# A change to a kernel

A Trainium2 kernel in Tile. Each change is traced through the code before it is run; then its result is given, and at the end why.

## The inputs

The reference program's inputs, by name, type and shape:

~~~text
x: float32 [4, 512, 512]
fside_BxS2xS2_0: float32 [4, 512, 512]
ctx_1024: float32 [4, 512, 256]
L0_attn_in_proj_weight: float32 [2048, 512]
L0_attn_conv1d_weight: float32 [1024, 1, 4]
L0_attn_x_proj_weight: float32 [160, 1024]
L0_attn_dt_proj_weight: float32 [1024, 128]
L0_attn_dt_proj_bias: float32 [1024]
L0_attn_A_log: float32 [1024, 16]
L0_attn_D: float32 [1024]
L0_attn_out_proj_weight: float32 [512, 1024]
L0_ffn_gate_w: float32 [16, 512]
L0_ffn_w1: float32 [16, 128, 512]
L0_ffn_w2: float32 [16, 512, 128]
L0_ffn_w3: float32 [16, 128, 512]
L0_ffn_ws_gate: float32 [512, 512]
L0_ffn_ws_up: float32 [512, 512]
L0_ffn_ws_down: float32 [512, 512]
L0_ffn_shared_gate_w: float32 [1, 512]
~~~

## The kernel

This version passes the check below. Parts that the changes do not touch are left out, as marked.

~~~python
from contextlib import ExitStack, contextmanager
import concourse.bass as bass
import concourse.tile as tile
from concourse import mybir
from concourse.masks import make_identity
from concourse._compat import with_exitstack
F32 = mybir.dt.float32
BF16 = mybir.dt.bfloat16
F16 = mybir.dt.float16
U32 = mybir.dt.uint32
I32 = mybir.dt.int32
AF = mybir.ActivationFunctionType
# ... lines 13 to 16 left out
P = 128
B = 4
L = 512
DM = 512
NT = L // P
NK = DM // P
DI = 1024
NC = DI // P
DS = 16
# ... lines 26 to 30 left out
NQC = P // CH
NG = DS // NJ
NP = 2
NU = NG * NQC // NP
UNITS = [(g + i, p) for g in range(0, NG, 2) for p in range(NQC // NP) for i in range(2)]
GROUPS = [(0, 2), (2, 2)]
# ... lines 37 to 39 left out
PE, ACT, POOL, SP = "PE", "Activation", "Pool", "SP"
STOP = 1e30
I2 = 256
E = 16
# ... lines 44 to 53 left out
        self.names, self.held, self.depth = [], {}, 2
# ... lines 55 to 60 left out
        self.held[name_of(t)] = pool, name
# ... lines 62 to 82 left out
        after = list(step(j))
# ... lines 84 to 98 left out
class Pace:
# ... lines 100 to 152 left out
    def update(self):
        ins = self.nc.cur_bb.bb.instructions
        while self.seen < len(ins):
# ... lines 156 to 170 left out
    def clear(self, wait, late=0):
        self.update()
        now = self.engine["DVE"] + late
        on = engines_in(wait) or {"DVE"}
# ... lines 175 to 186 left out
def following(b, c, n):
    return (b, c + n) if c + n < NC else (b + 1, c + n - NC)
class Steps:
# ... lines 190 to 192 left out
    def go(self):
        if not self.over:
            self.written += 1
            self.wait = next(self.gen, self)
            self.over = self.wait is self
            if self.over:
                self.wait = None
    def go_if_clear(self, due=0):
        if not self.over and self.pace.clear(self.wait, max(0, due - self.written) * LATE):
            self.go()
class Kernel:
    def __init__(self, ctx, tc, args):
# ... lines 205 to 211 left out
        self.us = ctx.enter_context(tc.tile_pool(name="us", bufs=NB_U))
# ... lines 213 to 228 left out
        T = B * NT
        self.junk = const.tile([P, DM], BF16, name="junk")
        self.idf = const.tile([P, T, 2], F32, name="idf")
        self.topw = const.tile([P, T, 2], F32, name="topw")
        self.amw = const.tile([P, B, NK + I2 // P], F32, name="amw")
        self.x1 = self.dram.tile([T, P, DM], F32, name="x1")
        self.x2 = self.dram.tile([T, P, DM], F32, name="x2")
        self.x3 = self.dram.tile([T, P, DM], F32, name="x3")
# ... lines 237 to 240 left out
        self.gz_d = self.dram.tile([B * NC, P, L], F32, name="gz_d")
        self.rows_d = self.dram.tile([B, 2 * DS, L], F32, name="rows_d")
        self.state = {b: {"u": [], "rep": {}, "bc": {}, "da": {}, "bu": {}, "h": {}} for b in range(B)}
        self.done = set()
# ... lines 245 to 345 left out
    def u_tile(self, b, c):
# ... lines 347 to 351 left out
        self.state[b]["u"].append(t)
        return t
    def front(self, b):
        nc, sb, st = self.nc, self.fsb, self.state[b]
# ... lines 356 to 398 left out
        yield PE, A.free, lambda: "dt" not in self.state[b - 1]
# ... lines 400 to 410 left out
        rows = sb.tile([2 * DS, L], F32, name="rows", bufs=1)
        nc.scalar.copy(rows, pbc[: 2 * DS])
        A.done(pbc)
        yield SP, rows
        nc.sync.dma_start(self.rows_d[b], rows)
        self.done.add(("rows", b))
    def first_front(self, sb, bank):
        nc, st = self.nc, self.state[0]
# ... lines 419 to 428 left out
        pairs = [(b, self.fsideT[b], 0, k) for b in range(B) for k in (0, 2)]
        pairs += [(b, self.ctxwT[b], NK, 0) for b in range(B)]
        each = -(-len(pairs) // NC)
        held = {}
        def columns(c):
            for i in range(c * each, min((c + 1) * each, len(pairs))):
                b, w, _, k = pairs[i]
                held[i] = self.sb.tile([P, NP, L], F32, name="h", bufs=5)
# ... lines 437 to 458 left out
        late = NC // 2
        def sums(c):
            self.x_proj_of(st, pdt, 0, c)
            if c < late:
# ... lines 463 to 468 left out
        some = self.small.tile([P, 1], F32, name="some", bufs=1)
        nc.scalar.activation(some, self.half[:, 0:1], AF.Exp)
        for c in range(late, NC):
            self.x_proj_of(st, pbc[: 2 * DS], 1, c)
        st["dt"] = self.sb.tile([P, L], F32, name="dt", bufs=1)
        nc.scalar.copy(st["dt"], pdt)
        bank.done(pdt)
        rows = sb.tile([2 * DS, L], F32, name="rows", bufs=1)
        nc.scalar.copy(rows, pbc[: 2 * DS])
        bank.done(pbc)
        nc.sync.dma_start(self.rows_d[0], rows)
        self.done.add(("rows", 0))
        for g in range(2):
            self.scan_bc(0, g)
    def first_gates(self, sb):
        nc = self.nc
        G = self.bank
        pz = {}
        def product(c):
            pz[c] = self.in_proj(0, G, self.xnT0, NC + c)
            return pz[c]
        def gate(c):
            if c + 4 < NC:
                self.load_win(0, sb, NC + c + 4)
            pz[c, "g"] = sb.tile([P, L], F32, name="gz0", bufs=3)
            nc.scalar.activation(pz[c, "g"], pz[c], AF.Tanh, scale=0.5)
            return pz[c, "g"]
        def gated(c):
            self.swish(pz[c, "g"], pz[c, "g"], pz[c])
            G.done(pz[c])
            return pz[c, "g"]
        def store(c):
            nc.sync.dma_start(self.gz_d[c], pz[c, "g"])
            self.done.add(("gate", 0, c))
        yield from G.staged(range(NC), product, gate, gated, store, freed=2)
        self.first.close()
    def scan_bc(self, b, g):
        assert ("rows", b) in self.done
        for s in range(2):
            t = self.sb.tile([P, L], F32, name=f"bc{s}{g}", bufs=1)
            src = self.rows_d[b, s * DS : (s + 1) * DS, :].rearrange("(j g) l -> g j l", j=NJ)[g]
            self.nc.sync.dma_start(t, src.unsqueeze(0).to_broadcast([CH, NJ, L]))
            self.state[b]["bc"][s, g] = t
    def delta(self, b, c):
        nc, sb, st = self.nc, self.sb, self.state[b]
        Z = self.bank
        first = (b, c) == (0, 0)
        ew, EW = (nc.vector, None) if first else (nc.gpsimd, POOL)
        yield PE, Z.free, lambda: "dt" in st and all(k >= (b, c) or x.over for k, x in self.deltas.items())
        pd = Z.take([P, L])
        nc.tensor.matmul(pd, self.wdt_sb[:, c * P : (c + 1) * P], st["dt"], start=True, stop=True)
        if c == NC - 1:
# ... lines 521 to 531 stand in the diff
        Z.done(pd)
        yield ACT
        nc.scalar.activation(e, e, AF.Exp, scale=-1.0)
        nc.scalar.activation(w, e, AF.Copy, bias=1.0)
        yield ACT
        if first:
            nc.vector.tensor_scalar_add(du, w, -1.0)
        else:
            nc.scalar.activation(du, w, AF.Copy, bias=-1.0)
# ... lines 541 to 551 stand in the diff
        ew.memset(delta[:, 0:1], STOP)
    def spread(self, b, c, p):
        st = self.state[b]
        rep = self.sb.tile([P, NP, 2, L], F32, name="rep", bufs=3)
        for i in range(NP):
            q = p * NP + i
            self.nc.sync.dma_start(
# ... lines 559 to 565 stand in the diff
        da = self.pscan.tile([P, NP, L], F32, name="da", bufs=2)
# ... lines 567 to 575 stand in the diff
        buf = st["bu"].pop((c, n)).rearrange("p j l -> p (j l)")
        self.nc.vector.tensor_tensor_scan(daf, daf, buf, 0.0, ALU.mult, ALU.add)
    def unit_out(self, b, c, n):
        st = self.state[b]
        g, p = UNITS[n]
        h = self.sb.tile([P, NP, L], F32, name="h", bufs=5)
        self.nc.vector.tensor_mul(h, st["da"].pop((c, n)), st["bc"][1, g].unsqueeze(1).to_broadcast([P, NP, L]))
        st["h"][c, g, p] = h
    def state_sums(self, b, c, g0):
        nc, st = self.nc, self.state[b]
        if g0 == 0:
            st["py"] = self.pscan.tile([P, L], F32, name="py", bufs=1)
            nc.tensor.matmul(st["py"], self.skips.pop((b, c)), st["u"][c], start=True, stop=False)
        py = st["py"]
        for g in range(g0, g0 + 2):
            for q in range(NQC):
                nc.tensor.matmul(
                    py[q * CH : (q + 1) * CH, :],
                    self.sel,
                    st["h"][c, g, q // NP][:, q % NP, :],
                    start=False,
                    stop=(g == NG - 1),
                )
    def skip(self, b, c):
        if b < B:
            self.skips[b, c] = t = self.sb.tile([P, P], F32, name="skip", bufs=2)
            self.nc.sync.dma_start(t, self.skipw[c])
    def gate(self, b, c):
        st = self.state[b]
        assert ("gate", b, c) in self.done
        st["gz"] = self.sb.tile([P, L], F32, name="gzl", bufs=1)
        self.nc.sync.dma_start(st["gz"], self.gz_d[b * NC + c])
    def gated(self, b, c):
        st = self.state[b]
        self.nc.vector.scalar_tensor_tensor(st["u"][c], st["py"], 0.5, st["gz"], ALU.mult, ALU.mult)
        self.done.add(("gated", b, c))
    def back(self, b, G):
        nc, tc, st = self.nc, self.tc, self.state[b]
        ew = nc.gpsimd if b < B - 1 else nc.vector
        EW = POOL if b < B - 1 else None
        group = max(i for i, (first, _) in enumerate(GROUPS) if first <= b)
        r0 = (b - GROUPS[group][0]) * L
        with ExitStack() as outer:
            keep = outer.enter_context(tc.tile_pool(name=f"keep{b}", bufs=1, reuse_waits="tile", side="right"))
            xn = keep.tile([P, NT, DM], F32, name="xn")
            with tc.tile_pool(name=f"out{b}", bufs=2, reuse_waits="tile", side="right") as sb:
                wout = self.wout_last
                if b < B - 1:
                    both = sb.tile([P, NC, DM], F32, name="wout", bufs=1)
                    wout = [both[:, c, :] for c in range(NC)]
                    for c in range(NC):
# ... lines 627 to 629 left out
                xr, po = {}, {}
                def load(t):
                    xr[t] = sb.tile([P, DM], F32, name="xr", bufs=4)
                    nc.sync.dma_start(xr[t], self.x[b, t * P : (t + 1) * P, :])
# ... lines 634 to 644 left out
                def added(t):
                    nc.vector.tensor_add(xr[t], xr[t], po[t])
                    G.done(po[t])
                    return xr[t]
                def store(t):
                    nc.sync.dma_start(self.x1[b * NT + t], xr[t])
                def scaled(t, scale):
                    self.ln_scaled(xn[:, t, :], xr[t], scale)
# ... lines 653 to 656 left out
                if b == B - 1:
# ... lines 658 to 662 left out
                ln = self.ln_stages(xr.get, scaled, b == B - 1)
                yield from G.staged(range(NT), product, added, ln[0], store, *ln[1:])
                self.done.add(("out_proj", b))
                if b == B - 2:
# ... lines 667 to 671 left out
            with tc.tile_pool(name=f"quant{b}", bufs=2, reuse_waits="tile", side="right") as sb:
                def load(t):
                    nc.sync.dma_start(xr[:, t, :], self.x1[b * NT + t])
                def add(t):
                    ew.tensor_add(xr[:, t, :], xr[:, t, :], xn[:, t, :])
                    return xr
                def keep_sum(t):
                    nc.sync.dma_start(self.x2[b * NT + t], xr[:, t, :])
                    return ln[0](t)
                def scaled(t, scale):
                    self.ln_scaled(xn[:, t, :], xr[:, t, :], scale)
# ... lines 683 to 690 left out
                yield xn, EW
                for t in range(NT):
                    ew.tensor_mul(xn[:, t, :I2], xn[:, t, :I2], xn[:, t, I2:])
                    if t % 2:
                        yield xn, EW
                if b == B - 1:
                    self.shared_weights()
                yield from self.quant_linear(sb, G, ew, xn, self.ctxwT[b], I2, self.amw[:, b, NK:])
                xr = sb.tile([P, NT, DM], F32, name="xr2", tag="w", bufs=1)
                for t in range(NT):
                    load(t)
                yield xr, EW
                ln = self.ln_stages(lambda t: xr[:, t, :], scaled, b == B - 1)
# ... lines 704 to 710 left out
    def quant_linear(self, sb, G, ew, x, wT, width, ramw):
        nc, small = self.nc, self.small
        EW = POOL if ew is nc.gpsimd else None
# ... lines 714 to 756 left out
        ps = {}
# ... lines 758 to 775 left out
        def row_of(cols):
            pr = G.take([P, 4, P])
            for j in range(4):
                nc.tensor.matmul(
                    pr[:, j, :], cols[:, j : j + 1].to_broadcast([P, P]), self.ident, start=True, stop=True
# ... lines 781 to 822 left out
        yield from G.staged(range(4), w_rows, w_largest)
        yield wsc, EW
        yield from scale(ew, wsc, rwsc)
        if not alone:
            yield ACT, rwsc, G.free
            drs = diagonal(rs, "drs", "xqT")
        lines = []
        def x_rows_or_line(i):
            if i % 3 != 2:
                return x_rows(i - i // 3)
            lines.append(row_of(rwsc if i == 2 else wsc))
            return lines[-1]
        def x_largest_or_none(i):
            return x_largest(i - i // 3) if i % 3 != 2 else lines[i // 3]
        def x_magic_or_kept(i):
            if i % 3 != 2:
                x_magic(i - i // 3)
            else:
                lines[i // 3] = kept(lines[i // 3], f"{'wsc' if i // 3 else 'rwsc'}_row")
        if alone:
            yield from G.staged(range(NT + 2), x_rows_or_line, x_largest_or_none, x_magic_or_kept, freed=2)
        else:
            for cols, name in (rwsc, "rwsc_row"), (wsc, "wsc_row"):
                lines.append(row_of(cols))
                yield ACT, lines[-1]
                lines[-1] = kept(lines[-1], name)
            yield PE, drs
            yield from G.staged(range(NT), x_rows, x_largest, x_magic, freed=2)
        rwsc_row, wsc_row = lines
        xqT = sb.tile([P, NK, L], BF16, name="xqT", tag="xqT", bufs=1)[:, :nk, :]
        rounded = staged(range(nk), w_scaled, w_magic, w_integer)
        for wait in staged(range(NT), x_integer, x_turned, nothing, x_kept, bank=G):
            yield wait, next(rounded, None)
        for wait in rounded:
            yield wait
        def product(t):
            ps[t] = G.take([P, DM])
            for k in range(nk):
                nc.tensor.matmul(
                    ps[t], xqT[:, k, t * P : (t + 1) * P], wqT[:, k, :], start=(k == 0), stop=(k == nk - 1)
                )
            return ps[t]
        def out(t):
            nc.vector.scalar_tensor_tensor(x[:, t, :], ps[t], xsc[:, t : t + 1], wsc_row, ALU.mult, ALU.mult)
            G.done(ps[t])
        yield PE, wqT, xqT
        yield from G.staged(range(NT), product, out)
    def moe_front(self, b, G, xn):
        nc, tc = self.nc, self.tc
        with tc.tile_pool(name=f"moe{b}", bufs=2, reuse_waits="tile", side="right") as sb:
            xnT = sb.tile([P, NK, L], F32, name="xnT3", bufs=1)
# ... lines 874 to 880 stand in the diff
                self.transposes(ps[t], xn[:, t, :], NK)
                return ps[t]
            def turned(t):
                nc.scalar.copy(xnT[:, :, t * P : (t + 1) * P], ps[t])
                G.done(ps[t])
            def weights(e):
                if e < NE - E and e not in ws:
                    ws[e] = sb.tile([P, W2], F32, name="ws13")
                    nc.sync.dma_start(ws[e], self.wexp[(E + e) * P : (E + e + 1) * P, :W2])
            for e in range(len(ws) + 2):
                weights(e)
            yield PE, xn
            yield from G.staged(range(NT), turn, turned)
            for e in range(NE - E):
                nc.sync.dma_start(w2[:, e, :], self.wexp[(E + e) * P : (E + e + 1) * P, W2:])
            sg = yield from self.route(sb, G, b, xnT, self.gate_sb)
            hs = {}
            def up(e):
                ps[e] = G.take([P, L])
                for k in range(NK):
                    o = (2 * k + 1) * P
                    nc.tensor.matmul(ps[e], ws[e][:, o : o + P], xnT[:, k, :], start=(k == 0), stop=(k == NK - 1))
                weights(e + 2)
                return ps[e]
            def gate_of(e):
                ps[e, "g"] = G.take([P, L])
                for k in range(NK):
                    o = 2 * k * P
                    nc.tensor.matmul(
                        ps[e, "g"], ws[e][:, o : o + P], xnT[:, k, :], start=(k == 0), stop=(k == NK - 1)
                    )
                return ps[e, "g"]
            def silu(e):
                hs[e] = xn[:, e, :]
                nc.scalar.activation(hs[e], ps[e, "g"], AF.Tanh, scale=0.5)
                return hs[e]
            def swish(e):
                self.swish(hs[e], hs[e], ps[e, "g"])
                G.done(ps[e, "g"])
            def times(e):
                nc.vector.scalar_tensor_tensor(hs[e], hs[e], 0.5, ps[e], ALU.mult, ALU.mult)
                G.done(ps[e])
                return hs[e]
            yield from staged(range(NE - E), gate_of, silu, swish, up, times, every=2, bank=G)
            def down(t):
                ps[t] = G.take([P, DM])
                for e, h in hs.items():
                    nc.tensor.matmul(
                        ps[t], h[:, t * P : (t + 1) * P], w2[:, e, :], start=(e == 0), stop=(e == NE - E - 1)
                    )
                return ps[t], xr[t]
            def add(t):
                nc.vector.scalar_tensor_tensor(xr[t], ps[t], sg[:, t : t + 1], xr[t], ALU.mult, ALU.add)
                G.done(ps[t])
                return xr[t]
            def store(t):
                nc.sync.dma_start(self.x3[b * NT + t], xr[t])
            for t in range(NT):
                load(t)
            yield PE, xn
            yield from G.staged(range(NT), down, add, store)
        self.done.add(("moe", b))
    def route(self, sb, G, b, xnT, gate):
        nc = self.nc
        yield PE, xnT, gate, G.free
        pl = G.take([P, NT, P])
        for t in range(NT):
            for k in range(NK):
                nc.tensor.matmul(
                    pl[:, t, : E + 1],
                    xnT[:, k, t * P : (t + 1) * P],
                    gate[:, k, :],
                    start=(k == 0),
                    stop=(k == NK - 1),
                )
        yield pl
        lg = pl[:, :, : E + 1]
        m = sb.tile([P, NT], F32, name="rt_m")
        nc.vector.tensor_reduce(m, lg[:, :, :E], AX.X, ALU.max, negate=True)
        p = sb.tile([P, NT, E + 1], F32, name="rt_p")
        nc.vector.tensor_add(p[:, :, :E], lg[:, :, :E], m.unsqueeze(2).to_broadcast([P, NT, E]))
        nc.vector.tensor_scalar(p[:, :, E], lg[:, :, E], -1.0, 80.0, ALU.mult, ALU.min)
        yield ACT, p
        nc.scalar.activation(lg, p, AF.Exp)
        yield pl
        sg = sb.tile([P, NT], F32, name="sg")
        nc.vector.tensor_scalar_add(sg, lg[:, :, E], 1.0)
        nc.vector.reciprocal(sg, sg)
        nc.vector.tensor_reduce(m, lg[:, :, :E], AX.X, ALU.add)
        nc.vector.reciprocal(m, m)
        nc.vector.tensor_mul(p[:, :, :E], lg[:, :, :E], m.unsqueeze(2).to_broadcast([P, NT, E]))
        G.done(pl)
        top = sb.tile([P, NT, 8], F32, name="rt_top")
        idx = sb.tile([P, NT, 8], U32, name="rt_idx")
        for t in range(NT):
            nc.vector.max(top[:, t, :], p[:, t, :E])
            nc.vector.max_index(idx[:, t, :], top[:, t, :], p[:, t, :E])
            if t % 2:
                yield
        nc.vector.tensor_copy(self.idf[:, b * NT : (b + 1) * NT, :], idx[:, :, 0:2])
        nc.vector.tensor_reduce(m, top[:, :, 0:2], AX.X, ALU.add)
        nc.vector.reciprocal(m, m)
        yield POOL, m
        nc.gpsimd.tensor_mul(
            self.topw[:, b * NT : (b + 1) * NT, :], top[:, :, 0:2], m.unsqueeze(2).to_broadcast([P, NT, 2])
        )
        self.done.add(("route", b))
        return sg
    def experts(self, sb, group, bank, ahead):
        nc = self.nc
        first, n = GROUPS[group]
        T, t0 = n * NT, first * NT
        NS = 2 * T + E - 1
        if sb is self.last:
            fixed = self.sort_fixed(sb, group)
        yield lambda: ("route", first + n - 1) in self.done
        if sb is not self.last:
            fixed = self.sort_fixed(sb, group)
            yield fixed
        place = lambda: (self.last, 8) if self.last else (sb, ahead)
        pos = sb.tile([P, T, 2], U32, name=f"pos{group}", bufs=1)
        tok = sb.tile([P, NS], U32, name=f"tok{group}", bufs=1)
        wrow = sb.tile([P, NS], U32, name=f"wrow{group}", bufs=1)
        count = sb.tile([1, 1], I32, name=f"count{group}", bufs=1)
        ws = {}
        def weights(s):
            ws[s] = place()[0].tile([P, W2 + DM], F32, name="wx")
            nc.gpsimd.indirect_dma_start(
                out=ws[s],
                out_offset=None,
                in_=self.wexp,
                in_offset=bass.IndirectOffsetOnAxis(ap=wrow[:, s : s + 1], axis=0),
                bounds_check=E * P - 1,
                oob_is_err=False,
            )
        yield from self.sort(sb, bank, group, fixed, pos, tok, wrow, count, lambda: [weights(s) for s in range(ahead)], min(ahead, 3))
        y_d = self.y_d[group]
        xr = {}
        def fetch(t):
            xr[t] = self.us.tile([P, DM], F32, name="xr4", tag="u")
            nc.sync.dma_start(xr[t], self.x3[t0 + t])
        def some():
            if sb is self.last and not xr and {("sums", 0), ("moe", B - 1)} <= self.done:
                for t in range(T):
                    fetch(t)
        yield from self.expert_tiles(group, place, bank, NS, tok, ws, count, weights, some, self.xn_d[group], y_d)
        self.done.add(("tiles", group))
        yield lambda: ("moe", first + n - 1) in self.done and ("begun", len(GROUPS) - 1) in self.done
        ys = {}
        def load(t):
            if t not in xr:
# ... lines 1032 to 1044 left out
            return *ys[t], xr[t]
        def add(t):
            for i in range(2):
                nc.vector.scalar_tensor_tensor(
                    xr[t], ys[t][i], self.topw[:, t0 + t, i : i + 1], xr[t], ALU.mult, ALU.add
                )
            return xr[t]
        def store(t):
            b, r = divmod(t0 + t, NT)
            nc.sync.dma_start(self.out[b, r * P : (r + 1) * P, :], xr[t])
        yield from staged(range(T), load, *[nothing] * (6 if sb is self.last else 3), add, store)
        self.done.add(("sums", group))
    def sort_fixed(self, sb, group):
        nc = self.nc
        T = GROUPS[group][1] * NT
        NS = 2 * T + E - 1
        def iota(name, pattern, base, mult):
            n = 1
            for _, size in pattern:
                n *= size
            t = sb.tile([P, n], F32, name=name, bufs=1)
            nc.gpsimd.iota(
                t, pattern=pattern, base=base, channel_multiplier=mult, allow_small_or_imprecise_dtypes=True
            )
            return t
        iota_e = iota("iota_e", [[1, E]], 0, 0)
        iota_p = iota("iota_p", [[1, P]], 0, 0)
        iota_s = iota("iota_s", [[1, NS]], 0, 0)
        tokf = iota("tokf", [[P, T]], 0, 1)
        lane = iota("lane", [[0, 1]], 0, 1)
        lower = sb.tile([P, P], F32, name="lower", bufs=1)
        nc.gpsimd.memset(lower, 1.0)
        nc.gpsimd.affine_select(lower, lower, [[1, P]], ALU.is_gt, 0.0, base=0, channel_multiplier=-1)
        ones = sb.tile([P, P], F32, name="ones", bufs=1)
        nc.gpsimd.memset(ones, 1.0)
        keep = sb.tile([P, E, T], F32, name="keep", bufs=1)
        nc.gpsimd.memset(keep, 1.0)
        nc.gpsimd.memset(keep[:, :, 0:1], 0.0)
        return iota_e, iota_p, iota_s, tokf, lane, lower, ones, keep
    def sort(self, sb, G, group, fixed, pos, tok, wrow, count, first_weights, few):
        nc = self.nc
        first, n = GROUPS[group]
        T, t0 = n * NT, first * NT
        NS = 2 * T + E - 1
        iota_e, iota_p, iota_s, tokf, lane, lower, ones, keep = fixed
        mk = [sb.tile([P, T, E], F32, name=f"mk{i}", bufs=1) for i in range(2)]
        for i in range(2):
            nc.vector.tensor_tensor(
                mk[i],
                iota_e.unsqueeze(1).to_broadcast([P, T, E]),
                self.idf[:, t0 : t0 + T, i : i + 1].to_broadcast([P, T, E]),
                ALU.is_equal,
            )
        both = sb.tile([P, T, E], F32, name="both", bufs=1)
        nc.vector.tensor_add(both, mk[0], mk[1])
        yield both, G.free
        flat = both.rearrange("p t e -> p (t e)")
        pr = G.take([P, 2, T, E])
        nc.tensor.matmul(pr[:, 0].rearrange("p t e -> p (t e)"), lower, flat, start=True, stop=True)
        nc.tensor.matmul(pr[:, 1].rearrange("p t e -> p (t e)"), ones, flat, start=True, stop=True)
        yield pr
        early = sb.tile([P, T, E], F32, name="early", bufs=1)
        nc.vector.tensor_copy(early, pr[:, 0])
        tot = sb.tile([P, E, T], F32, name="tot", tag="both", bufs=1)
        nc.vector.tensor_copy(tot, pr[:, 1].rearrange("p t e -> p e t"))
        G.done(pr)
        run = sb.tile([P, E, T], F32, name="run", bufs=1)
        nc.vector.tensor_tensor_scan(
            run.rearrange("p e t -> p (e t)"),
            keep.rearrange("p e t -> p (e t)"),
            tot.rearrange("p e t -> p (e t)"),
            0.0,
            ALU.mult,
            ALU.add,
        )
        yield
        n = sb.tile([P, E], F32, name="n_tiles", bufs=1)
        nc.vector.tensor_scalar(n, run[:, :, T - 1], (P - 1) / 2.0, 1.0 / P, ALU.add, ALU.mult)
        nc.vector.tensor_scalar(n, n, MAGIC, -MAGIC, ALU.add, ALU.add)
        end = sb.tile([P, E], F32, name="end", bufs=1)
        nc.vector.tensor_tensor_scan(end, ones[:, :E], n, 0.0, ALU.mult, ALU.add)
        nc.vector.tensor_copy(count, end[0:1, E - 1 :])
        first = sb.tile([P, E], F32, name="first", bufs=1)
        nc.vector.tensor_sub(first, end, n)
        nc.vector.tensor_scalar_mul(first, first, float(P))
        past = sb.tile([P, NS, E], F32, name="past", tag="wx")
        nc.vector.tensor_tensor(
            past,
            iota_s.unsqueeze(2).to_broadcast([P, NS, E]),
            end.unsqueeze(1).to_broadcast([P, NS, E]),
            ALU.is_ge,
        )
        ex = sb.tile([P, NS], F32, name="ex", bufs=1)
        nc.vector.tensor_reduce(ex, past, AX.X, ALU.add)
        nc.vector.tensor_scalar(ex, ex, float(P), lane, ALU.mult, ALU.add)
        nc.vector.tensor_copy(wrow, ex)
        none = sb.tile([P, NS], F32, name="none", bufs=1)
        nc.vector.tensor_scalar(none, ex, float(E * P), float(T * P), ALU.is_ge, ALU.mult)
        yield wrow, POOL, lambda: group == 0 or ("tiles", group - 1) in self.done
        first_weights()
        yield
        nc.vector.tensor_sub(run, run, tot)
        nc.vector.tensor_add(run, run, first.unsqueeze(2).to_broadcast([P, E, T]))
        nc.vector.tensor_add(early, early, run.rearrange("p e t -> p t e"))
        posf = sb.tile([P, T, 2], F32, name="posf", bufs=1)
        for i in range(2):
            nc.vector.tensor_mul(mk[i], mk[i], early)
            nc.vector.tensor_reduce(posf[:, :, i], mk[i], AX.X, ALU.add)
        nc.vector.tensor_copy(pos, posf)
        sl = sb.tile([P, T, 2], F32, name="sl", bufs=1)
        nc.vector.tensor_scalar(sl, posf, -(P - 1) / 2.0, 1.0 / P, ALU.add, ALU.mult)
        nc.vector.tensor_scalar(sl, sl, MAGIC, -MAGIC, ALU.add, ALU.add)
        rm = sb.tile([P, T, 2], F32, name="rm", bufs=1)
        nc.vector.scalar_tensor_tensor(rm, sl, -float(P), posf, ALU.mult, ALU.add)
        yield G.free
        pk = G.take([P, NS])
        for t in range(0, T, 2):
            at_r = sb.tile([P, 2, 2, P], F16, name="at_r", tag="xT", bufs=few)
            nc.vector.tensor_tensor(
                at_r,
                iota_p.rearrange("p (a b q) -> p a b q", a=1, b=1).to_broadcast([P, 2, 2, P]),
                rm[:, t : t + 2, :].unsqueeze(3).to_broadcast([P, 2, 2, P]),
# ... lines 1167 to 1169 left out
            nc.vector.tensor_tensor(
                at_s,
                iota_s.rearrange("p (a b q) -> p a b q", a=1, b=1).to_broadcast([P, 2, 2, NS]),
                sl[:, t : t + 2, :].unsqueeze(3).to_broadcast([P, 2, 2, NS]),
                ALU.is_equal,
            )
            nc.vector.tensor_mul(
                at_s,
                at_s,
                tokf[:, t : t + 2].rearrange("p (a b q) -> p a b q", b=1, q=1).to_broadcast([P, 2, 2, NS]),
            )
            for j in range(2):
                for i in range(2):
                    nc.tensor.matmul(
                        pk, at_r[:, j, i, :], at_s[:, j, i, :], start=(t + j + i == 0), stop=(t + j == T - 1 and i == 1)
# ... lines 1185 to 1190 left out
    def expert_tiles(self, group, place, bank, NS, tok, ws, count, weights, some, xn_d, y_d):
        nc = self.nc
        xs, rows = {}, xn_d.shape[0]
        sure, likely = 2 * rows // P, 2 * rows // P + E // 2
        counts = {}
        @contextmanager
        def part(s, engine, out=None, n=1):
# ... lines 1198 to 1205 left out
            if s < likely:
                with real.Else():
                    some = self.identb.unsqueeze(1).to_broadcast([P, n, P])
# ... lines 1209 to 1214 left out
        def load(s):
            xs[s] = place()[0].tile([P, DM], F32, name="xs")
            nc.gpsimd.indirect_dma_start(
# ... lines 1218 to 1221 left out
                bounds_check=rows - 1,
# ... lines 1223 to 1271 left out
        while ended < NS:
            while loaded < NS and loaded - ended < place()[1]:
                load(loaded)
                loaded += 1
            self.done.add(("begun", group))
            if loaded == NS:
                some()
            while started < loaded and len(going) < bank.depth:
                going.append(Steps(self.pace, steps(started)))
                started += 1
            self.pace.update()
            one = min(going, key=lambda g: self.pace.ready(g.wait))
            yield one.wait
            one.go()
            if one.over:
                going.remove(one)
                ended += 1
    def run(self, ctx):
        nc, tc = self.nc, self.tc
        self.ps = ctx.enter_context(tc.tile_pool(name="ps", bufs=1, space=PSUM, side="right"))
        self.bank = Bank(self.ps, "bank_a", "bank_b", "bank_g")
        scan = ExitStack()
        self.pscan = scan.enter_context(tc.tile_pool(name="pscan", bufs=1, space=PSUM))
        w = scan.enter_context(tc.tile_pool(name="w1", bufs=1))
        self.sb = scan.enter_context(tc.tile_pool(name="sb1", bufs=2))
        self.convw_sb = w.tile([P, NC, DC], F32, name="convw_sb")
        nc.sync.dma_start(self.convw_sb, self.convw)
        nc.vector.tensor_scalar_mul(self.convw_sb, self.convw_sb, 0.5)
        self.bdt_sb = w.tile([P, NC], F32, name="bdt_sb")
        nc.sync.dma_start(self.bdt_sb, self.bdt)
        self.a_sb = w.tile([P, NQ, NG], F32, name="a_sb")
        nc.sync.dma_start(self.a_sb, self.alog)
        nc.scalar.activation(self.a_sb, self.a_sb, AF.Exp)
        nc.vector.tensor_scalar(self.a_sb, self.a_sb, -1.0, -1e-27, ALU.mult, ALU.min)
        self.wx_sb = w.tile([P, NC, DTR + 2 * DS], F32, name="wx_sb")
        self.wdt_sb = w.tile([P, DI], F32, name="wdt_sb")
        self.win_sb = {}
        with tc.tile_pool(name="front", bufs=2) as fsb:
            self.fsb = fsb
            self.first = ExitStack()
            sb = self.first.enter_context(tc.tile_pool(name="first", bufs=1))
            self.xnT0 = sb.tile([P, NK, L], F32, name="xnT0", bufs=1)
            self.bank.add(self.pscan, "py")
            self.first_front(sb, self.bank)
            self.bank.names.remove((self.pscan, "py"))
            self.deltas, self.copies = {}, []
            for c in range(2):
                self.steps_of(0, c)
                self.skip(0, c)
            self.end(self.deltas[0, 0])
            self.spread(0, 0, 0)
            for g in range(2, NG):
                self.scan_bc(0, g)
# ... lines 1325 to 1331 stand in the diff
            backs.due = lambda slot: BACK_STEPS * (slot - NC * NU) / DUE
            self.fronts.due = lambda slot: FRONT_STEPS * slot / DUE
            self.scan_batch(0, [Steps(self.pace, self.first_gates(sb))])
            for b in range(1, B - 1):
                self.scan_batch(b, [backs])
            assert self.fronts.over
        self.done.add("fronts")
        self.scan_batch(B - 1, [backs, routed])
        self.finish(B - 1, 0)
        self.finish(B - 1, 1)
        scan.close()
        ps = ctx.enter_context(tc.tile_pool(name="ps2", bufs=1, space=PSUM, reuse_waits="tile"))
        self.bank.add(ps, *(f"bank_{i}" for i in range(5)))
        self.bank.depth = 3
        self.last = ctx.enter_context(tc.tile_pool(name="last", bufs=8, reuse_waits="tile"))
        self.early = ctx.enter_context(tc.tile_pool(name="early", bufs=1, reuse_waits="tile"))
        last = Steps(self.pace, self.experts(self.last, 1, self.bank, 8))
        steps = [backs, routed, last]
        while steps:
            self.table = False
            self.pace.update()
            first = last if ("route", B - 1) in self.done and ("begun", 1) not in self.done else backs
            one = min(steps, key=lambda x: self.pace.ready(x.wait) - (x is first) * FIRST)
            assert self.pace.ready(one.wait) < float("inf")
            one.go()
            if one.over:
                steps.remove(one)
    def backs(self, stack):
        for b in range(B):
            if b == B - 2:
                yield lambda: "fronts" in self.done
                self.esb = stack.enter_context(self.tc.tile_pool(name="experts", bufs=2, side="right"))
                self.done.add("pool")
            yield from self.back(b, self.bank)
    def first_experts(self):
        yield lambda: "pool" in self.done
        for y_d, (_, n) in zip(self.y_d, GROUPS):
            rest = y_d[(2 * n * NT + E // 2) * P :, :]
            self.nc.sync.dma_start(rest, self.x.rearrange("b l d -> (b l) d")[: rest.shape[0], :])
            yield SP
        yield from self.experts(self.esb, 0, self.bank, 2)
    def no_table(self):
        return not self.table
    def end(self, steps, others=()):
        while not steps.over:
            self.table = False
            for x in [steps, *others]:
                if self.pace.ready(x.wait) < float("inf") and not x.over:
                    x.go()
                    break
    def finish(self, b, n):
        if n == 0:
            self.state_sums(b, NC - 1, NG // 2)
        elif n == 1:
            self.gated(b, NC - 1)
    def scan_batch(self, b, beside):
        self.started.add(b)
        for i in range(NC * NU):
            c, n = divmod(i, NU)
            self.table = False
# ... lines 1392 to 1398 stand in the diff
                self.state_sums(b, c - 1, NG // 2)
            if b and not c:
                self.finish(b - 1, n)
            self.more(beside, 3500)
            self.unit_scan(b, c, n)
            if n == 1 and c:
                self.gated(b, c - 1)
            self.more(beside, 1200)
            self.unit_out(b, c, n)
            if n == 2:
                self.gate(b, c)
                self.steps_of(*following(b, c, 2))
# ... lines 1411 to 1429 stand in the diff
    def steps_of(self, b, c):
        if b < B:
            self.deltas[b, c] = Steps(self.pace, self.delta(b, c))
    def more(self, beside, rest):
        self.pace.rest = rest
        for x in [*self.deltas.values(), self.fronts, *beside, self.fronts, *beside]:
            x.go_if_clear(x.due(self.slot) if x.due else 0)
@with_exitstack
def decoder_layer(ctx: ExitStack, tc: tile.TileContext, args):
    with tc.manual_schedule(engines=None):
        Kernel(ctx, tc, args).run(ctx)
def _laid_out(i):
    import numpy as np
    ins = {}
    ins["x"] = i["x"]
    ins["win"] = i["L0_attn_in_proj_weight"].reshape(2 * NC, P, NK, P).transpose(0, 3, 2, 1)
    ins["convw"] = i["L0_attn_conv1d_weight"].reshape(NC, P, DC).transpose(1, 0, 2)
    ins["skipw"] = np.zeros((NC, P, P), np.float32)
    ins["skipw"][:, range(P), range(P)] = i["L0_attn_D"].reshape(NC, P)
    ins["wx"] = i["L0_attn_x_proj_weight"].reshape(DTR + 2 * DS, NC, P).transpose(2, 1, 0)
    ins["wdt"] = i["L0_attn_dt_proj_weight"].T
    ins["bdt"] = i["L0_attn_dt_proj_bias"].reshape(NC, P).T
    ins["alog"] = i["L0_attn_A_log"].reshape(NQ, CH, NJ, NG).transpose(1, 2, 0, 3).reshape(P, NQ, NG)
    ins["wout"] = i["L0_attn_out_proj_weight"].reshape(DM, NC, P).transpose(2, 1, 0)
    ins["fside"] = i["fside_BxS2xS2_0"]
    ins["fsideT"] = i["fside_BxS2xS2_0"].transpose(0, 2, 1)
    ins["ctxw"] = i["ctx_1024"]
    ins["ctxwT"] = i["ctx_1024"].transpose(0, 2, 1)
    gate = np.concatenate([i["L0_ffn_gate_w"], i["L0_ffn_shared_gate_w"]])
    ins["gatew"] = gate.reshape(E + 1, NK, P).transpose(2, 1, 0)
    w1 = np.concatenate([i["L0_ffn_w1"], i["L0_ffn_ws_gate"].reshape(NE - E, P, DM)])
    w3 = np.concatenate([i["L0_ffn_w3"], i["L0_ffn_ws_up"].reshape(NE - E, P, DM)])
    w13 = np.stack([w1, w3], 1).reshape(NE, 2, P, NK, P).transpose(0, 4, 3, 1, 2).reshape(NE, P, NK * 2 * P)
    down = i["L0_ffn_ws_down"].T.reshape(NE - E, P, DM)
    w2 = np.concatenate([i["L0_ffn_w2"].transpose(0, 2, 1), down])
    ins["wexp"] = np.concatenate([w13, w2], 2).reshape(NE * P, NK * 2 * P + DM)
    return {name: np.ascontiguousarray(a) for name, a in ins.items()}
def kernel(**inputs):
    import numpy as np
    import concourse.bacc as bacc
    from concourse.bass_utils import run_bass_kernel_spmd
    ins = _laid_out({name: np.asarray(a) for name, a in inputs.items()})
    nc = bacc.Bacc("TRN2", target_bir_lowering=False, num_devices=1)
    args = {
        name: nc.dram_tensor(f"in_{name}", a.shape, mybir.dt.from_np(a.dtype), kind="ExternalInput").ap()
        for name, a in ins.items()
    }
    args["out"] = nc.dram_tensor("out_0", (B, L, DM), F32, kind="ExternalOutput").ap()
    with tile.TileContext(nc) as tc:
        decoder_layer(tc, args)
    r = run_bass_kernel_spmd(nc, [{f"in_{name}": a for name, a in ins.items()}], core_ids=[0])
    return r.results[0]["out_0"]
~~~

## The check

Each version is built for the chip and then run in the instruction-level simulator with its race detector on. The run must end, and the outputs must be finite and agree with the reference within bounds. A version can fail by a data race, a semaphore race, a deadlock, NaN or inf, wrong values, a read of memory that it has not written, or a refusal by the build. The simulator fills memory that was never written with NaN and refuses most reads of bytes that still belong to an earlier tile. Tile gives a tile its slot at its first write; tiles of one tag take their slots in the order in which the code first writes them, while other ready work may be reordered; a deadlock over slots is found when the kernel is built.

## Change 1, to the kernel above

~~~diff
--- before.py
+++ after.py
@@ -521,11 +521,11 @@
             del st["dt"]
         bias = self.bdt_sb[:, c : c + 1]
         e = sb.tile([P, L], F32, name="sp_e", bufs=1)
-        w = sb.tile([P, L], F32, name="sp_w", bufs=1)
         r = sb.tile([P, L], F32, name="sp_r", bufs=1)
         dd = sb.tile([P, 2, L], F32, name="dd", bufs=2)
         st["dd", c] = dd
         delta, du = dd[:, 0, :], dd[:, 1, :]
+        w = delta
         yield ACT, pd
         nc.scalar.activation(e, pd, AF.Abs, bias=bias)
         nc.scalar.activation(r, pd, AF.Relu, bias=bias)
@@ -541,11 +541,11 @@
         yield ACT, self.no_table
         self.table = True
         nc.scalar.activation(w, w, AF.Ln)
-        yield du, EW
+        yield dd, EW
         ew.tensor_sub(e, e, du)
         yield EW
         ew.tensor_add(e, e, r)
-        yield w, EW
+        yield dd, EW
         ew.tensor_add(delta, e, w)
         yield EW
         ew.tensor_mul(du, delta, st["u"][c])
@@ -559,7 +559,7 @@
                 rep[:, i], st["dd", c][q * CH : (q + 1) * CH].unsqueeze(1).to_broadcast([CH, NJ, 2, L])
             )
         st["rep"][c, p] = rep
-    def unit_inputs(self, b, c, n):
+    def unit_decays(self, b, c, n):
         nc, st = self.nc, self.state[b]
         g, p = UNITS[n]
         rep = st["rep"][c, p]
@@ -567,9 +567,15 @@
         for i in range(NP):
             q = c * NQC + p * NP + i
             nc.scalar.activation(da[:, i, :], rep[:, i, 0, :], AF.Exp, scale=self.a_sb[:, q, g : g + 1])
-        bu = self.sb.tile([P, NP, L], F32, name="bu", bufs=2)
-        nc.gpsimd.tensor_mul(bu, st["bc"][0, g].unsqueeze(1).to_broadcast([P, NP, L]), rep[:, :, 1, :])
-        st["da"][c, n], st["bu"][c, n] = da, bu
+        st["da"][c, n] = da
+    def unit_products(self, b, c, n):
+        nc, st = self.nc, self.state[b]
+        g, p = UNITS[n]
+        bu = self.sb.tile([P, NP, L], F32, name="bu", bufs=3)
+        nc.gpsimd.tensor_mul(
+            bu, st["bc"][0, g].unsqueeze(1).to_broadcast([P, NP, L]), st["rep"][c, p][:, :, 1, :]
+        )
+        st["bu"][c, n] = bu
     def unit_scan(self, b, c, n):
         st = self.state[b]
         daf = st["da"][c, n].rearrange("p j l -> p (j l)")
@@ -874,7 +880,7 @@
             w2 = sb.tile([P, NE - E, DM], F32, name="ws2", bufs=1)
             ws, xr, ps = dict(self.ws), {}, {}
             def load(t):
-                xr[t] = sb.tile([P, DM], F32, name="xr3", bufs=4)
+                xr[t] = sb.tile([P, DM], F32, name="xr3", bufs=3)
                 nc.sync.dma_start(xr[t], self.x2[b * NT + t])
             def turn(t):
                 ps[t] = G.take([P, NK, P])
@@ -1325,7 +1331,9 @@
             self.spread(0, 0, 1)
             self.copies.append((0, 1, 0))
             self.fronts = Steps(self.pace, (w for b in range(1, B) for w in self.front(b)))
-            self.unit_inputs(0, 0, 0)
+            self.unit_decays(0, 0, 0)
+            for n in range(2):
+                self.unit_products(0, 0, n)
             pool = ctx.enter_context(ExitStack())
             routed = Steps(self.pace, self.first_experts())
             backs = Steps(self.pace, self.backs(pool))
@@ -1392,7 +1400,10 @@
             self.slot = b * NC * NU + i
             nb, nc = following(b, c, (n + 1) // NU)
             if nb < B:
-                self.unit_inputs(nb, nc, (n + 1) % NU)
+                self.unit_decays(nb, nc, (n + 1) % NU)
+            nb, nc = following(b, c, (n + 2) // NU)
+            if nb < B:
+                self.unit_products(nb, nc, (n + 2) % NU)
             if n == 4:
                 self.state_sums(b, c, 0)
             if n == 0 and c:
@@ -1411,19 +1422,21 @@
             if n == 5:
                 self.skip(*following(b, c, 2))
                 self.copies.append((*following(b, c, 1), 1))
-            if n == 7:
+            if n == 6:
                 self.copies.append((*following(b, c, 2), 0))
             while self.copies:
                 db, dc, p = self.copies[0]
                 if db < B:
-                    late = (db, dc) == following(b, c, 1) and n == NU - 2 + p or (db, dc) == (b, c)
+                    late = (db, dc) == following(b, c, 1) and n == NU - 3 + 2 * p or (db, dc) == (b, c)
                     if late:
                         self.end(self.deltas[db, dc], [*self.deltas.values(), self.fronts, *beside])
                     elif not self.deltas[db, dc].over or self.pace.ready(self.state[db]["dd", dc]) > self.pace.engine["DVE"]:
                         break
                     self.spread(db, dc, p)
                 self.copies.pop(0)
-            if b + 1 < B and c == NC - 1 and n in (4, 7):
+            if b + 1 < B and c == NC - 1 and n in (3, 7):
+                while ("rows", b + 1) not in self.done:
+                    self.fronts.go()
                 for g in range(2):
                     self.scan_bc(b + 1, g + (n == 7) * 2)
             self.more(beside, 0)
~~~

### Trace

1. The diff, hunk by hunk.
   - `delta`: tile `sp_w` (bufs=1) goes; `w = delta`, the first half of `dd` (bufs=2).
   - `yield du, EW` and `yield w, EW` become `yield dd, EW`.
   - `unit_inputs` splits into `unit_decays` (ACT, PSUM `da`) and `unit_products` (Pool, SBUF `bu`, bufs 2 to 3).
   - `moe_front`: tag `xr3` goes from bufs=4 to bufs=3.
   - `run`: the prologue issues one decay and two products.
   - `scan_batch`: products run two units ahead; the `copies` append moves from n==7 to n==6; the forced spread moves to `NU - 3 + 2 * p`; the `scan_bc` slots go from (4, 7) to (3, 7), with a loop stepping `self.fronts`.

2. Constants. `g + (n == 7) * 2` over two groups gives NG=4, so NJ=4; CH*NJ=P gives CH=32 and NQC=4; NU=4*4/2=8. UNITS is (0,0),(1,0),(0,1),(1,1),(2,0),(3,0),(2,1),(3,1). Thus `rep[c,0]` serves units 0,1,4,5 and `rep[c,1]` serves 2,3,6,7.

3. Does aliasing `w` with `delta` destroy a value? The order is `w = e + 1` into delta, `du = w - 1`, Ln in place, `e - du`, `e + r`, then `ew.tensor_add(delta, e, w)`. That add reads and writes the same elements at the same addresses. Nothing else writes delta before it, and `memset(delta[:, 0:1], STOP)` still follows the multiply that reads delta. The ACT, DVE and Pool accesses are to one Tile tile, whose dependencies Tile tracks. The values are unchanged.

4. Does the earlier first write of `dd` meet an unreleased slot? `steps_of(c+2)` is called at n==2 of channel c, and `dd` of c+2 takes the slot of `dd` of c. The last reader of that one, `spread(c,1)`, is forced by slot 7 of channel c-1. For c=0 both spreads stand in the prologue. The readers are in the program before the new write, so the slot closes.

5. Are three `bu` slots enough? The prologue makes units 0 and 1. Slot 0 makes unit 2 before unit 0's scan, so three are live. Slot 3 makes unit 5 while 3 and 4 are live; unit 2 was scanned in slot 2. At channel 7, slot 7 the product is (b+1, 0, unit 1), with units 7 and next 0 live. The pop key `(c, n)` was set two slots before. Three are enough.

6. Does a product read `rep` before its spread is issued? Slot 6 makes unit 0 of channel c+1, which needs `rep[c+1,0]`; the forced spread for p=0 is at the end of slot 5. Slot 0 of c+1 makes unit 2, needing `rep[c+1,1]`, forced at the end of slot 7. The FIFO agrees: `(c+1,0)` was appended at slot 6 of c-1, `(c+1,1)` at slot 5 and `(c+2,0)` at slot 6.

7. Does the earlier append overtake the three `rep` slots? `(c+1,1)` reuses the slot of `(c,0)`, whose last reads are unit 5's product at slot 3 and decay at slot 4; its append is at slot 5. `(c+2,0)` reuses `(c,1)`, whose last reads are unit 7's product at slot 5 and decay at the start of slot 6; its append is later in slot 6. Both readers precede the writer.

8. `scan_bc` at n=3 rewrites `bc00..bc11` (bufs=1). The last old use of group 1 is `unit_out` of unit 3, earlier in slot 3; the product of unit 3 was in slot 1. The first use by batch b+1 is at slot 6. Groups 2 and 3 are rewritten at slot 7 after unit 7's `unit_out`, and first used at slot 2. The `while` loop satisfies the assert in `scan_bc`, but `fronts.go()` does not test the wait on `A.free`. The bank's `take` is left out, so what a forced step does there is undecided.

9. Operands and space: the Pool product reads and writes SBUF only, and `da` is written by ACT in PSUM, so the engines are legal. `bu` adds 4 KiB per partition, `sp_w` gives back 2 KiB and `xr3` gives back 2 KiB while the moe pool is open. The total cannot be formed.

10. Are three `xr3` slots enough for its loop? The lines are `for t in range(NT): load(t)`, then `yield PE, xn`, then `yield from G.staged(range(NT), down, add, store)`. NT = 512/128 = 4. All four loads are written before any consumer.
    - load(0), load(1), load(2): the DMAs take slots 0, 1, 2.
    - load(3): its first write needs the slot of `xr[0]`, which is free only after `add(0)` on DVE and `store(0)`, a `nc.sync.dma_start` reading `xr[0]`.
    - `store(0)` is issued on the same SP queue, in code after load(3).

11. Can `store(0)` pass load(3)? The whole kernel is under `with tc.manual_schedule(engines=None)`, and `Pace` and `Steps` arrange the instruction order by hand, reading `cur_bb.bb.instructions`. With the written order kept on SP, load(3) waits on the release behind `store(0)`, and `store(0)` stands behind load(3). DVE may finish `add(0)`, but that alone does not release the slot, since the store also reads it. That is a cycle. A reorder of ready work could lift `store(0)` over load(3), because no data links them; the printed lines do not state what `engines=None` permits. The old count of 4 matched NT, so the passing kernel never met this. Each batch runs `moe_front`, and with the written order kept on SP the cycle does not depend on timing.

12. Weighing: steps 3 to 8 close the scan pipeline, apart from the unseen forced bank step. The `xr3` cut leaves four loads before the first release with three slots, and the freeing store sits on the blocked queue. A slot deadlock found during the build is the forecast; the remaining chance of a pass rests on the scheduler moving the store ahead.

Verdict before the run: it deadlocks (chance of passing: 24 in 100).

### Result

The version deadlocked.

~~~text
DeadlockException: Deadlock detected!
Tile xr3_3801 (needed by I-3802, InstDMACopy from kernel.py::884) is waiting for a slot of tag 'xr3' (without tag= or offset=, a tile's tag is its name) of pool 'moe0' (bufs=3); all of that tag's slots are held by xr3_3795, xr3_3797, xr3_3799.
Tile da_3907 (needed by I-3908, InstActivation from kernel.py::569) is waiting for a slot of tag 'da' (without tag= or offset=, a tile's tag is its name) of pool 'pscan' (bufs=2); all of that tag's slots are held by da_3839, da_3858.
Tile bu_3944 (needed by I-3945, InstTensorTensor from kernel.py::575) is waiting for a slot of tag 'bu' (without tag= or offset=, a tile's tag is its name) of pool 'sb1' (bufs=3); all of that tag's slots are held by bu_3842, bu_3861, bu_3910.
Tile bank_a_3948 (needed by I-3949, InstMatmult from kernel.py::519) is waiting for a slot of tag 'bank_a' (without tag= or offset=, a tile's tag is its name) of pool 'ps' (bufs=1); all of that tag's slots are held by bank_a_3874.
If the tiles on a line above must be live at the same time, raise bufs= for their tag or give some of them another tag.
  line 1491, in kernel: with tile.TileContext(nc) as tc:
~~~

## Trying a fix

Steps 10 and 11 found this fault: `xr3_3801` lacks a slot, and tag `xr3` of pool `moe0` (bufs=3) is held by 3795, 3797 and 3799. With all four loads written before any store, a repair needs room for four rows; the slot of `xnT`, whose readers are all written earlier, supplies it.

~~~diff
--- before.py
+++ after.py
@@ -881,5 +881,5 @@
             ws, xr, ps = dict(self.ws), {}, {}
             def load(t):
-                xr[t] = sb.tile([P, DM], F32, name="xr3", bufs=3)
+                xr[t] = rows[:, t, :]
                 nc.sync.dma_start(xr[t], self.x2[b * NT + t])
             def turn(t):
@@ -942,4 +942,5 @@
             def store(t):
                 nc.sync.dma_start(self.x3[b * NT + t], xr[t])
+            rows = sb.tile([P, NT, DM], F32, name="xr3", tag="xnT3", bufs=1)
             for t in range(NT):
                 load(t)
~~~

All four loads now write one 8 KiB tile in the equally large slot of `xnT`. Its last readers, the `gate_of` and `up` matmuls, precede them, so no load waits on a later store. The separate `xr3` slots go, which lowers the moe pool's space. The loads may now hold SP until those matmuls end. The main open risk is the forced `self.fronts.go()` in `scan_batch`, which bypasses the bank wait and was never reached cleanly. Chance of passing: 75 in 100.

The patched version passed the check.

The run confirms that four loads into one tile in the slot of `xnT` build and give right values; the patched version was not run on a chip. It cures the fault and keeps the change's hunks, except that tag `xr3` goes. It gives up any overlap of these loads with the last `gate_of` and `up` matmuls. The forecast's "was never reached cleanly" is false: the loop around `self.fronts.go()` is passed while instructions are traced, before the ordering that failed. The printed lines do not show whether its body ran.

## Why change 1 failed

The deciding rule is that, when all of a tag's slots are held, the tag's next first write waits for the release of an earlier tile, and that release waits for every use of that tile. The check states that a tile takes its slot at its first write, and the message shows the fourth load waiting while the first three tiles hold the slots. With `bufs=3` that load waits for `store(0)`, which stands after it on the same SP queue. Before the change, `bufs=4` in `load` equalled NT, so no load waited for a `store` written after it.

On a chip. The build stops while the instructions are being ordered, so no program exists and nothing reaches a chip.

The trace in hindsight. Steps 10 and 11 decided it. The result settles the doubt in step 11 about `engines=None`: the store was not lifted over the load.

Recounted: NT = 4, NU = 8, and the figures for `bu`, `rep` and `dd` hold. Step 9 gives `bu` growth as 4 KiB, and NP*L*4 = 2*512*4 = 4096 bytes agrees. Its open total is settled for the patched version, which fits: one more slot for `bu`, no `sp_w`, and no slots of its own for `xr3`.

Step 8 left the forced `self.fronts.go()` open because the bank's lines are left out. The patched version keeps that loop and passes, so it did no harm in this build. The `da`, `bu` and `bank_a` lines name no fault that steps 5 to 8 missed; they went with the first line once the four loads shared a tile.

To carry over. When a tag's `bufs` is lowered, count how many of its tiles the code first writes before the instruction that frees the first one, and see whether that freeing instruction stands, with the written order kept as under `manual_schedule`, later on the same queue as the blocked write, or waits for one that does or for the blocked write itself.
